# A change to a kernel

A Trainium2 kernel in raw Bass. Each change is traced through the code before it is run; then its result is given, and at the end why.

## The inputs

The reference program's inputs, by name, type and shape:

~~~text
x: float32 [8, 1024, 64]
adj: float32 [1024, 1024]
L0_gnn_H: float32 [1024, 64]
L0_gnn_W: float32 [64, 64]
L0_gnn_W_ind: float32 [64, 64]
L0_gnn_a_node: float32 [64]
L0_gnn_a_gn: float32 [64]
L0_gnn_a_ge: float32 [64]
L0_gnn_fcW: float32 [64, 128]
L0_gnn_fcb: float32 [128]
L0_gnn_av: float32 [128]
L1_gnn_node_embeddings: float32 [1024, 16]
L1_gnn_Wq: float32 [64, 64]
L1_gnn_bq: float32 [64]
L1_gnn_Wk: float32 [64, 64]
L1_gnn_bk: float32 [64]
L1_gnn_Wv: float32 [64, 64]
L2_gnn_embedding: float32 [1024, 16]
L2_gnn_weight: float32 [16, 3, 64, 64]
L2_gnn_bias: float32 [16, 64]
L3_gnn_net_params: float32 [8192]
~~~

## The kernel

This version passes the check below. Parts that the changes do not touch are left out, as marked.

~~~python
from contextlib import ExitStack
import concourse.bass as bass
from concourse import mybir
F32 = mybir.dt.float32
F32R = mybir.dt.float32r
BF16 = mybir.dt.bfloat16
I32 = mybir.dt.int32
ALU = mybir.AluOpType
ACT = mybir.ActivationFunctionType
AX = mybir.AxisListType
P = 128
B = 8
N = 1024
F = 64
E = 64
NT = N // P
BP = B // 2
BF = B * F
HALF = N // 2
# ... lines 20 to 25 left out
C_ID = 0
# ... lines 27 to 40 left out
W_FCB = W_FC + 2 * P
# ... lines 42 to 51 left out
def program(nc, x_nat, x_tr, adj_tr, h_nat, h_tr, consts, weights, w01, w2, emb_bias, out):
    ctx = ExitStack()
    with ctx:
        def sb(name, shape, dt=F32):
            return ctx.enter_context(nc.sbuf_tensor(name, shape, dt))
        stage_sems = []
        def sem(name):
            stage_sems.append(nc.alloc_semaphore(name))
            return stage_sems[-1]
# ... lines 61 to 64 left out
        PS = ctx.enter_context(nc.psum_tensor("PS", [P, 8, 512], F32))
        ADJH = sb("ADJH", [P, NT, N], F32R)
        ADJL = sb("ADJL", [P, NT, N], F32R)
        CN = sb("CN", [P, CW])
        WT = sb("WT", [P, WW])
        SLOT = NT * BF
# ... lines 71 to 83 left out
        ident = CN[:, C_ID:C_ID + P]
# ... lines 85 to 87 left out
        def wt(at, n, rows=P):
            return WT[0:rows, at:at + n]
        def tile(t):
            return slice(t * P, (t + 1) * P)
# ... lines 92 to 111 left out
        def norm_scales(dve, n, at=0):
# ... lines 113 to 121 left out
            dve.tensor_scalar(v, v, 1.0 / F, EPS, ALU.mult, ALU.add).then_inc(ln_var, 1)
# ... lines 123 to 192 left out
        consts_in, weights_in, xT_in, x_in, hT_in, hN_in, one_ready = (
            sem(s) for s in ("consts_in", "weights_in", "xT_in", "x_in", "hT_in", "hN_in", "one_ready"))
        adj_in = [sem(f"adj_in{i}") for i in range(4)]
        adjh_ready, adjl_ready, rest_seen, rest_ready, xwh_ready = (
            sem(s) for s in ("adjh_ready", "adjl_ready", "rest_seen", "rest_ready", "xwh_ready"))
        h_ready, h_out, xw_ready, xw_out = sem("h_ready"), sem("h_out"), sem("xw_ready"), sem("xw_out")
        hT_ready, hT_outA, hT_outD = sem("hT_ready"), sem("hT_outA"), sem("hT_outD")
        mask_ready, degB_ready, eff_ready, rank_ready = sem("mask_ready"), sem("degB_ready"), sem("eff_ready"), sem("rank_ready")
        rank_done = sem("rank_done")
        s_ready, s_copied, s_out, ex_max, ex_done = sem("s_ready"), sem("s_copied"), sem("s_out"), sem("ex_max"), sem("ex_done")
        hg_ready, hg_out = sem("hg_ready"), sem("hg_out")
        ind_ready, ind_scale, ind_out = sem("ind_ready"), sem("ind_scale"), sem("ind_out")
        et_ready, et_outA, et_outD = sem("et_ready"), sem("et_outA"), sem("et_outD")
        rz_ready, agg_ready, agg_out, aex_done, he_ready = (
            sem(s) for s in ("rz_ready", "agg_ready", "agg_out", "aex_done", "he_ready"))
        heT_ready, heT_out, fce_ready, the_done, se_ready, sm_ready, seB_ready, seB_out = (
            sem(s) for s in ("heT_ready", "heT_out", "fce_ready", "the_done", "se_ready", "sm_ready", "seB_ready", "seB_out"))
        zero_set, dstep, degT_ready, kq_ready, first_ready, sl = (
            sem(s) for s in ("zero_set", "dstep", "degT_ready", "kq_ready", "first_ready", "sl"))
        dn = [0]
        with nc.Block() as block:
# ... lines 214 to 234 left out
            def _(act):
# ... lines 236 to 243 left out
                for t in range(NT):
                    act.wait_ge(h_ready, t + 1)
                    act.activation(HP[:, t, :], PS[:, (2 * t) % 4, :], ACT.Copy, bias=1.0).then_inc(h_out, 1)
                    act.wait_ge(xw_ready, t + 1)
                    act.activation(XWH[:, t, :], PS[:, (2 * t + 1) % 4, :], ACT.Copy).then_inc(xwh_ready, 1)
                for q in range(BP):
                    act.wait_ge(hT_ready, 2 * q + 1)
                    act.activation(HT[:, q, 0:HALF], PS[:, 4 + (2 * q) % 4, :], ACT.Copy).then_inc(hT_outA, 1)
                    split_adj(q)
                for q in range(BP):
# ... lines 254 to 258 left out
                    if q >= 1:
                        act.wait_ge(ex_max, q)
                        act.activation(EX[:, q - 1, :], EX[:, q - 1, :], ACT.Exp, bias=nmx[:, q - 1:q],
                                       accum_out=Zs[:, q - 1:q]).then_inc(ex_done, 1)
                    split_adj(4 + q)
                act.wait_ge(ex_max, BP)
                act.activation(EX[:, 3, :], EX[:, 3, :], ACT.Exp, bias=nmx[:, 3:4],
                               accum_out=Zs[:, 3:4]).then_inc(ex_done, 1)
# ... lines 267 to 287 left out
                act.activation(AEX[:, :, :], AG[:, :, :], ACT.Exp, bias=CN[:, C_M1:C_M1 + 1]).then_inc(aex_done, 1)
# ... lines 289 to 295 left out
                for par in range(2):
                    act.activation(THE[:, par:BP:2, :], PS[:, 6 + par, 0:2 * P].rearrange("p (a c) -> p a c", c=P), ACT.Tanh,
                                   bias=wt(W_FCB, 1)).then_inc(the_done, 1)
# ... lines 299 to 304 left out
            def _(dve):
# ... lines 306 to 315 left out
                dve.tensor_scalar(limT, maskT, BIG, NEG, ALU.mult, ALU.add).then_inc(mask_ready, 1)
# ... lines 317 to 321 left out
                for q in range(BP):
                    dve.wait_ge(hT_ready, 2 * q + 2)
                    dve.tensor_copy(HT[:, q, HALF:N], PS[:, 4 + (2 * q + 1) % 4, :]).then_inc(hT_outD, 1)
# ... lines 325 to 329 left out
                for q in range(BP):
# ... lines 331 to 338 left out
                    dve.tensor_reduce(nmx[:, q:q + 1], EX[:, q, :], AX.X, ALU.max, negate=True).then_inc(ex_max, 1)
# ... lines 340 to 354 left out
                dve.scalar_tensor_tensor(degE[:, :], none[:, :], float(E), degH[:, :], ALU.mult, ALU.add).then_inc(degT_ready, 1)
# ... lines 356 to 360 left out
                dve.tensor_reduce(rest_max[:, NT:NT + 1], rest_max[:, 0:NT], AX.X, ALU.max).then_inc(rest_ready, 1)
# ... lines 362 to 375 left out
                dve.tensor_reduce(kq[:, :], kst[:, :], AX.X, ALU.add).then_inc(kq_ready, 1)
# ... lines 377 to 410 left out
            def _(pe):
# ... lines 412 to 421 left out
                for q in range(BP):
                    for half in range(2):
# ... lines 424 to 426 left out
                        pe.matmul(PS[:, 4 + u % 4, :], wt(W_H, P), XT[:, q, half * HALF:(half + 1) * HALF],
# ... lines 428 to 431 left out
                for half in range(2):
                    ins = pe.matmul(PS[:, half, :], CN[0:64, C_ONE:C_ONE + P], maskT[0:64, half * HALF:(half + 1) * HALF],
# ... lines 434 to 437 left out
                def node_scores(q):
                    for half in range(2):
# ... lines 440 to 442 left out
                        pe.matmul(PS[:, 4 + u % 4, :], wt(W_AN, P), HT[:, q, half * HALF:(half + 1) * HALF],
# ... lines 444 to 448 left out
                for half in range(2):
                    ins = pe.matmul(PS[:, 2 + half, :], CN[0:64, C_UP:C_UP + P], effT[0:64, half * HALF:(half + 1) * HALF],
                                    start=True, stop=True)
                ins.then_inc(rank_ready, 1)
                for t in range(NT):
                    for q in range(BP):
                        ins = pe.matmul(PS[:, 0, t * B + 2 * q:t * B + 2 * q + 2], HT[:, q, tile(t)], wt(W_GN, 2),
# ... lines 456 to 463 left out
                def industry(t):
# ... lines 465 to 471 left out
                    for m in range(NT):
                        pe.matmul(deg, ADJH[:, m, tile(t)], ONR[:, :], start=(m == 0), stop=False, skip_group_check=True)
                    with pe.If(rest > 0):
                        for m in range(NT):
                            pe.matmul(deg, ADJL[:, m, tile(t)], ONR[:, :], start=False, stop=False, skip_group_check=True)
# ... lines 477 to 479 left out
                for q in range(BP):
# ... lines 481 to 484 left out
                    for t in range(NT):
                        ins = pe.transpose(PS[:, 4 + 2 * (q % 2) + t // 4, (t % 4) * P:(t % 4 + 1) * P],
                                           EX[:, q, tile(t)], ident)
# ... lines 488 to 496 left out
                pe.transpose(PS[0:NT, 5, 0:P], degE[:, :], ident).then_inc(kq_ready, 1)
# ... lines 498 to 503 left out
                for a in range(2):
                    ins = pe.transpose(PS[:, 5, tile(a)], HE[:, 2 * a:2 * a + 2, :].rearrange("p a f -> p (a f)"), ident)
# ... lines 506 to 508 left out
                for q in range(BP):
                    ins = pe.matmul(PS[:, 6 + q % 2, tile(q // 2)], wt(W_FC + (q % 2) * P, P), HET[:, q // 2, :], start=True, stop=True)
                ins.then_inc(fce_ready, 1)
                pe.wait_ge(the_done, 2)
                for q in range(BP):
                    ins = pe.matmul(PS[:, 5, q:q + 1], THE[:, q, :], wt(W_AV, 1), start=True, stop=True)
# ... lines 515 to 536 left out
        sel_ready, small_ready, gath_ready, ts_ready, lg_ready, th_ready, xc_ready, be_ready, cc_ready = (
            sem(s) for s in ("sel_ready", "small_ready", "gath_ready", "ts_ready", "lg_ready", "th_ready",
                             "xc_ready", "be_ready", "cc_ready"))
        d_ready, m_ready, z_ready, e_ready, t_ready, wp_ready, wd_ready, zd_ready, acc_done, g_done, zq_step, z_init, agh_ready, agl_ready = (
            sem(s) for s in ("d_ready", "m_ready", "z_ready", "e_ready", "t_ready", "wp_ready", "wd_ready",
# ... lines 542 to 544 left out
        with nc.Block() as block:
# ... lines 546 to 551 left out
            def _(pe):
# ... lines 553 to 558 left out
                def gather(s):
                    pe.matmul(PS[:, s, :], SEL[:, s, :], AGH[:, :], start=True, stop=False, skip_group_check=True)
                    pe.matmul(PS[:, s, :], SEL[:, s, :], AGL[:, :], start=False, stop=True,
                              skip_group_check=True).then_inc(gath_ready, 1)
# ... lines 563 to 566 left out
                for t in range(NT):
# ... lines 568 to 570 left out
                    pe.matmul(acc, zero16[:, 0:P], zero16[:, :], start=True, stop=False, skip_group_check=True)
                    with pe.Fori(first[t], first[t + 1]) as j:
                        for s in range(PE_MIXED):
                            pe.wait_ge(m_ready, SLOTS * j + (s + 1))
                            pe.matmul(PS[:, s, :], ident, S0[:, s, :], start=False, stop=True,
                                      skip_group_check=True).then_inc(z_ready, 1)
                        pe.wait_ge(ts_ready, j + 1)
                        small(j + 1)
                        for s in range(SLOTS):
# ... lines 580 to 583 left out
                            pe.matmul(acc, ident, S0[:, s, :], start=False, stop=True,
                                      skip_group_check=True).then_inc(acc_done, 1)
                            gather(s)
            @block.vector
            def _(dve):
# ... lines 589 to 593 left out
                def small(j, tile_at):
                    dve.wait_ge(small_ready, j + 1)
                    dve.tensor_tensor(TS[:, :, :], PS[:, 4, 0:SLOTS * 17].rearrange("p (s c) -> p s c", c=17),
                                      HM[:, bass.ds(tile_at, 1), :].broadcast_to([P, SLOTS, 17]), ALU.add).then_inc(ts_ready, 1)
# ... lines 598 to 605 left out
                for t in range(NT):
# ... lines 607 to 610 left out
                    with dve.Fori(first[t], first[t + 1]) as j:
# ... lines 612 to 624 left out
                        def mixed(s):
                            dve.wait_ge(m_ready, SLOTS * j + (s + 1))
                            dve.tensor_tensor(S0[:, s, :], S0[:, s, :], PS[:, s, :], ALU.add).then_inc(zd_ready, 1)
# ... lines 628 to 638 left out
                        dve.tensor_reduce(ZQ[:, :], CC[:, :, :].rearrange("p s b -> p b s"), AX.X, ALU.add).then_inc(zq_step, 1)
                        elu(1)
                        dve.wait_ge(zq_step, 2 * j + 1)
                        dve.tensor_tensor(ZN[:, t % 2, :], ZN[:, t % 2, :], ZQ[:, :], ALU.add).then_inc(zq_step, 1)
# ... lines 643 to 652 left out
            def _(act):
                first = first_turns(act)
                act.activation(AGH[:, :], AGBD[:, :, :].rearrange("p b f -> p (b f)"), ACT.Copy).then_inc(agh_ready, 1)
                def small(j):
# ... lines 657 to 659 left out
                    act.activation(XC[:, :, :], LG[:, :, :], ACT.Exp).then_inc(xc_ready, 1)
                    act.wait_ge(th_ready, j + 1)
                    act.activation(BE[:, :, :], TH[:, :, :], ACT.Copy, scale=0.5, bias=0.5).then_inc(be_ready, 1)
                small(0)
                for t in range(NT):
                    with act.Fori(first[t], first[t + 1]) as j:
                        for s in range(SLOTS):
                            if s < PE_MIXED:
                                act.wait_ge(z_ready, PE_MIXED * j + (s + 1))
                            else:
                                act.wait_ge(zd_ready, (SLOTS - PE_MIXED) * j + (s - PE_MIXED + 1))
                            act.activation(S1[:, s, :], (PS if s < PE_MIXED else S0)[:, s, :], ACT.Exp,
                                           bias=CN[:, C_M1:C_M1 + 1]).then_inc(e_ready, 1)
# ... lines 673 to 675 left out
                    for b in range(B):
                        c = slice(b * F, (b + 1) * F)
                        ins = act.activation(GN[:, t, c], PS[:, 5 + t % 2, c], ACT.Copy, bias=-1.0, scale=ZN[:, t % 2, b:b + 1])
# ... lines 679 to 699 left out
        X1 = node_major(3)
# ... lines 701 to 703 left out
        th_diff, gT_r, iT_r, gT_o, iT_o, fc_ready, tn_done, av_done, kap_ready, gx_ready, kap_scaled, ig_scaled, ig_ready = (
            sem(s) for s in ("th_diff", "gT_r", "iT_r", "gT_o", "iT_o", "fc_ready", "tn_done", "av_done", "kap_ready",
                             "gx_ready", "kap_scaled", "ig_scaled", "ig_ready"))
        xr_ready, x1_centredP, x1_centredD, x1_doneP, x1_doneD = (
            sem(s) for s in ("xr_ready", "x1_centredP", "x1_centredD", "x1_doneP", "x1_doneD"))
        def x1_norm(engine, q, half):
            c = slice(4 * half, 4 * half + 4)
            return norm_apply(engine, X1[:, c, tile(q)], 2 * NT * q + 8 * half, 4, 2)
        with nc.Block() as block:
            @block.vector
            def _(dve):
# ... lines 715 to 720 left out
                for q in range(BP):
                    if q + 1 < BP:
                        difference(2 * q + 2)
                    x = X1[:, :, tile(q)]
                    dve.wait_ge(kap_ready, q + 1)
                    dve.tensor_scalar(KP[:, q, :, :], KP[:, q, :, :], 0.5, 0.5, ALU.mult, ALU.add).then_inc(kap_scaled, 1)
# ... lines 727 to 732 left out
                    dve.tensor_tensor(x, x, GN[:, :, tile(q)], ALU.add).then_inc(xr_ready, 1)
                    dve.wait_ge(xr_ready, q + 1)
                    first = 2 * NT * q
                    norm_stats(dve, lambda i: X1[:, (i - first) // 2, (2 * q + i % 2) * F:(2 * q + i % 2 + 1) * F],
# ... lines 737 to 746 left out
            def _(pool):
# ... lines 748 to 754 left out
                for q in range(BP):
                    pool.wait_ge(iT_r, q + 1)
                    pool.tensor_tensor(X1[:, :, tile(q)], IND[:, :, tile(q)], GN[:, :, tile(q)], ALU.subtract).then_inc(ig_ready, 1)
                    pool.wait_ge(gT_r, q + 1)
                    pool.wait_ge(ig_ready, q + 1)
                    pool.tensor_tensor(GN[:, :, tile(q)], GN[:, :, tile(q)], XN[:, :, tile(q)], ALU.add).then_inc(gx_ready, 1)
# ... lines 761 to 765 left out
            def _(act):
                def features_out(q):
                    for ready, dst, bank, done in ((gT_r, q % 2, 0, gT_o), (iT_r, 2 + q % 2, 2, iT_o)):
                        act.wait_ge(ready, q + 1)
                        if q >= 2:
                            act.wait_ge(fc_ready, 8 * (q - 1))
                        act.activation(FT[:, dst, :], PS[:, bank:bank + 2, :].rearrange("p a c -> p (a c)"), ACT.Copy).then_inc(done, 1)
# ... lines 773 to 777 left out
                for b in range(B):
                    if b >= 2:
                        act.wait_ge(av_done, b - 1)
                    for v in range(4 * b, 4 * b + 4):
                        act.wait_ge(fc_ready, v + 1)
                        half = v % 2
                        act.activation(TNH[:, (v // 2) % 4, half * HALF:(half + 1) * HALF], PS[:, 4 + v % HRING, :], ACT.Tanh,
                                       bias=wt(W_FCB, 1)).then_inc(tn_done, 1)
# ... lines 786 to 791 left out
            def _(pe):
                def turn(q):
                    if q >= 1:
                        pe.wait_ge(gT_o, q)
                    for t in range(NT):
                        ins = pe.transpose(PS[:, t // 4, (t % 4) * P:(t % 4 + 1) * P], GN[:, t, tile(q)], ident)
# ... lines 798 to 800 left out
                    for t in range(NT):
                        ins = pe.transpose(PS[:, 2 + t // 4, (t % 4) * P:(t % 4 + 1) * P], IND[:, t, tile(q)], ident)
                    ins.then_inc(iT_r, 1)
                def hidden(b):
                    q = b // 2
                    for v in range(4 * b, 4 * b + 4):
# ... lines 807 to 810 left out
                        pe.matmul(PS[:, 4 + v % HRING, :], wt(W_FC + (b % 2) * P, P),
                                  FT[:, (2 if w else 0) + q % 2, half * HALF:(half + 1) * HALF],
                                  start=True, stop=True).then_inc(fc_ready, 1)
                def score(b):
                    pe.wait_ge(th_diff, b + 1)
                    for t in range(NT):
                        at = b // 2 * 2 * NT + 2 * t + b % 2
                        ins = pe.matmul(PS[:, 7, at:at + 1], TNH[:, (2 * b + 1) % 4, tile(t)], wt(W_AV, 1), start=True, stop=True)
# ... lines 819 to 823 left out
                        turn(b // 2 + 1)
                    if b >= 1:
                        score(b - 1)
                score(B - 1)
        free_semaphores()
        X1T = feature_major(0)
        VH = rounded("VH", 5 * SLOT, [P, NT, BF])
        VL = rounded("VL", 6 * SLOT, [P, NT, BF])
        AV = node_major(1)
        KT = [arena[:, 4 * SLOT + i * N:4 * SLOT + (i + 1) * N] for i in range(2)]
        QT = [arena[:, 4 * SLOT + (2 + i) * N:4 * SLOT + (3 + i) * N] for i in range(2)]
        RING = 4
# ... lines 836 to 866 stand in the diff
                rest = pe.value_load(has_rest[0:1, 0:1], min_val=0, max_val=1)
                for t in range(NT):
                    if t >= 4:
                        pe.wait_ge(xT1_outD if t % 2 else xT1_outA, (t - 4) // 2 + 1)
                    for q in range(BP):
                        ins = pe.transpose(PS[:, t % 4, tile(q)], X1[:, t, tile(q)], ident)
                    ins.then_inc(xT1_ready, 1)
                pe.wait_ge(xT1_outA, 4)
                pe.wait_ge(xT1_outD, 4)
                for t in range(NT):
                    if t >= 2:
                        pe.wait_ge(v_out, t - 1)
                    for q in range(BP):
                        ins = pe.matmul(PS[:, 4 + t % 2, tile(q)], X1T[:, q, tile(t)], wt(W_V, P), start=True, stop=True)
                    ins.then_inc(v_ready, 1)
                for t in range(NT):
                    if t >= 2:
# ... lines 884 to 952 stand in the diff
                for t in range(0, NT, 2):
                    act.wait_ge(xT1_ready, t + 1)
                    act.activation(X1T[:, :, tile(t)], PS[:, t % 4, :].rearrange("p (q c) -> p q c", c=P), ACT.Copy).then_inc(xT1_outA, 1)
                for t in range(NT):
                    act.wait_ge(v_ready, t + 1)
                    act.activation(VH[:, t, :], PS[:, 4 + t % 2, :], ACT.Copy).then_inc(v_h, 1)
                for t in range(0, NT, 2):
# ... lines 960 to 974 stand in the diff
                projected("Q", 0, q_ready, QT, W_BQ, q_out)
                for i in range(PAIRS):
                    q, m = i // NT, i % NT
                    if m == LAG and q >= 1:
                        sums_out(q - 1)
                    if i >= RING:
# ... lines 981 to 988 stand in the diff
                        projected("Q", q + 1, q_ready, QT, W_BQ, q_out)
                sums_out(BP - 1)
            @block.gpsimd
            def _(pool):
                def scaled_values(i):
                    q, m = i // NT, i % NT
                    if i == 0:
                        pool.wait_ge(av1_outA, 4)
                        pool.wait_ge(av1_outD, 4)
                    pool.wait_ge(rz1_ready, i + 1)
                    if i >= RING:
                        pool.wait_ge(pv_done, i - RING + 1)
                    pool.tensor_tensor(AVN[:, i % RING, :, :], groups(AV[:, m, tile(q)]), spread(RZ[:, i, :]),
                                       ALU.mult).then_inc(avn_ready, 1)
                def apply_norm(q, k):
                    half, x = k % 2, X1[:, (k % 2) * 4:(k % 2) * 4 + 4, tile(q)]
# ... lines 1005 to 1014 left out
                for i in range(PAIRS):
# ... lines 1016 to 1019 left out
                for k in range(4):
                    apply_norm(BP - 2, k)
                apply_norm(BP - 1, 0)
                apply_norm(BP - 1, 2)
            @block.vector
            def _(dve):
                for t in range(1, NT, 2):
                    dve.wait_ge(xT1_ready, t + 1)
                    dve.tensor_copy(X1T[:, :, tile(t)], PS[:, t % 4, :].rearrange("p (q c) -> p q c", c=P)).then_inc(xT1_outD, 1)
                for t in range(NT):
                    dve.wait_ge(v_h, t + 1)
                    dve.tensor_tensor(VL[:, t, :], PS[:, 4 + t % 2, :], bits(VH[:, t, :]), ALU.subtract).then_inc(v_out, 1)
# ... lines 1032 to 1043 stand in the diff
                def norm_pair(q):
                    norm_scales(dve, 2 * NT, 2 * NT * q)
# ... lines 1046 to 1061 stand in the diff
                        if m == 0:
                            statistics(q - 2, 3)
# ... lines 1064 to 1072 stand in the diff
                dve.wait_ge(centredD, 1)
                dve.wait_ge(ln_rstd, 2 * BP)
                scale().then_inc(x2_doneD, 1)
        X2 = node_major(3)
        XA = node_major(4)
        XX = sb("XX", [P, B, 2, F])
        ZH = rounded("ZH", 5 * SLOT, [P, NT, BF])
        ZL = rounded("ZL", 6 * SLOT, [P, NT, BF])
        XG = node_major(1)
        X3 = node_major(0)
        W01F = arena[:, 0:D * F]
        W2F = arena[:, D * F:2 * D * F]
# ... lines 1085 to 1092 left out
        w_in, wh_ready, wl_ready, bo_ready, bo_out, init_done = (
            sem(s) for s in ("w_in", "wh_ready", "wl_ready", "bo_ready", "bo_out", "init_done"))
        z_h, z_l, a1_ready, a1_outA, a1_outD, a2_ready, a2_out = (
            sem(s) for s in ("z_h", "z_l", "a1_ready", "a1_outA", "a1_outD", "a2_ready", "a2_out"))
        kT_ready, k2_h, k2_l, gs_h, gs_l, gT_ready, g2_out, y_ready, acc_step, x3_done = (
            sem(s) for s in ("kT_ready", "k2_h", "k2_l", "gs_h", "gs_l", "gT_ready", "g2_out", "y_ready", "acc_step", "x3_done"))
        n_h, n_l, xx_ready, sy_ready, sy_added, x3_sum, x3_centred = (
            sem(s) for s in ("n_h", "n_l", "xx_ready", "sy_ready", "sy_added", "x3_sum", "x3_centred"))
# ... lines 1101 to 1109 left out
        def turn_round(t):
            return rounds.index((t, None))
        def product_round(t, j):
            return rounds.index((t, j))
        with nc.Block() as block:
# ... lines 1115 to 1120 left out
            def _(pool):
# ... lines 1122 to 1129 left out
                for t in range(NT):
                    pool.tensor_tensor(groups(X3[:, t, :]), groups(X2[:, t, :]),
                                       BO[:, t:t + 1, :].broadcast_to([P, B, F]), ALU.add).then_inc(init_done, 1)
# ... lines 1133 to 1144 left out
                for t in range(NT):
                    if t + 1 < NT:
                        low_parts(t + 1)
                    for j in range(4):
                        x = X3[:, t, (j // 2) * 4 * F:(j // 2 + 1) * 4 * F]
                        for d in range(DS):
# ... lines 1151 to 1154 left out
                            pool.tensor_tensor(x, x, SY[:, n % 4, :], ALU.add).then_inc(sy_added, 1)
# ... lines 1156 to 1220 left out
            def _(dve):
# ... lines 1222 to 1241 left out
                def statistics(t):
                    dve.wait_ge(acc_step, (DH - DS) * 4 * (t + 1))
                    dve.wait_ge(sy_added, DS * 4 * (t + 1))
                    dve.tensor_tensor(X3[:, t, :], X3[:, t, :], YD[t % 2], ALU.add).then_inc(x3_sum, 1)
                    dve.wait_ge(x3_sum, t + 1)
                    norm_stats(dve, lambda i: X3[:, t, (i - B * t) * F:(i - B * t + 1) * F], range(B * t, B * t + B))
# ... lines 1248 to 1254 left out
                for t in range(NT):
                    for j in range(4):
# ... lines 1257 to 1262 left out
                        for d in range(DH - DS):
# ... lines 1264 to 1267 left out
                            else:
                                dve.wait_ge(acc_step, steps)
                                ins = dve.scalar_tensor_tensor(acc, y, WT[:, e:e + 1], acc, ALU.mult, ALU.add)
                            ins.then_inc(acc_step, 1)
                            steps += 1
                        if t >= 1 and j == 0:
                            statistics(t - 1)
# ... lines 1275 to 1279 left out
                statistics(NT - 1)
# ... lines 1281 to 1284 left out
            def _(pe):
# ... lines 1286 to 1302 left out
                def banks_free(rnd):
                    if rnd < 2:
                        return
                    t, j = rounds[rnd - 2]
                    if j is None:
                        pe.wait_ge(k2_l, 2 * t + 2)
                        pe.wait_ge(g2_out, 2 * t + 2)
                    else:
                        pe.wait_ge(acc_step, (DH - DS) * (4 * t + j + 1))
                        pe.wait_ge(sy_ready, DS * (4 * t + j + 1))
                def turn(t):
                    at = 4 * (turn_round(t) % 2)
                    banks_free(turn_round(t))
                    pe.wait_ge(xx_ready, 2 * t + 2)
                    for b in range(B):
                        ins = pe.transpose(PS[:, at + b // 4, tile(b % 4)], XX[:, b, :, :].rearrange("p k f -> p (k f)"), ident)
                    ins.then_inc(kT_ready, 1)
                    pe.wait_ge(gs_l, t + 1)
                    for b in range(B):
                        ins = pe.transpose(PS[:, at + 2 + b // 4, tile(b % 4)], GS[:, t % 2, b, :, :].rearrange("p k f -> p (k f)"), ident)
                    ins.then_inc(gT_ready, 1)
                def products(t, j):
                    g, dh = j // 2, j % 2
                    at = 4 * (product_round(t, j) % 2)
                    banks_free(product_round(t, j))
                    pe.wait_ge(k2_l, 2 * t + g + 1)
                    pe.wait_ge(g2_out, 2 * t + g + 1)
                    c = slice(dh * DH * F, (dh + 1) * DH * F)
# ... lines 1331 to 1347 left out
        lt_ready, lt_out, z_r, z1_h, z1_l, z2_out, x4_centredP, x4_centredD, x4_doneP, x4_doneD, stored = (
            sem(s) for s in ("lt_ready", "lt_out", "z_r", "z1_h", "z1_l", "z2_out", "x4_centredP", "x4_centredD",
                             "x4_doneP", "x4_doneD", "stored"))
        NB = 2 * BP
        with nc.Block() as block:
# ... lines 1353 to 1360 left out
            def _(pe):
                rest = pe.value_load(has_rest[0:1, 0:1], min_val=0, max_val=1)
                def spread_nodes(u):
# ... lines 1364 to 1366 left out
                    for half in range(2):
                        c = slice(half * HALF, (half + 1) * HALF)
# ... lines 1369 to 1371 left out
                        for m in range(NT):
                            pe.matmul(acc, NH[:, m, tile(q)], ADJH[:, m, c], start=(m == 0), stop=False, skip_group_check=True)
                        with pe.If(rest > 0):
                            for m in range(NT):
                                pe.matmul(acc, NH[:, m, tile(q)], ADJL[:, m, c], start=False, stop=False, skip_group_check=True)
                        for m in range(NT):
                            ins = pe.matmul(acc, NL[:, m, tile(q)], ADJH[:, m, c], start=False, stop=(m == NT - 1), skip_group_check=True)
                        ins.then_inc(lt_ready, 1)
                def features(u):
# ... lines 1381 to 1384 left out
                    elif u >= BP + 2:
                        pe.wait_ge(z2_out, u - 1 - BP)
                    for t in range(NT):
                        ins = pe.matmul(PS[:, 4 + 2 * (u % 2) + t // 4, (t % 4) * P:(t % 4 + 1) * P], LT[:, u % 4, tile(t)],
                                        wt(W_L3 + layer * P, P), start=True, stop=True)
# ... lines 1390 to 1422 left out
            def _(dve):
# ... lines 1424 to 1427 left out
                for q in range(BP):
                    dve.wait_ge(z_r, BP + q + 1)
                    dve.scalar_tensor_tensor(X4[:, :, tile(q)], product(BP + q), 0.0, X3[:, :, tile(q)],
                                             ALU.max, ALU.add).then_inc(z2_out, 1)
# ... lines 1432 to 1501 left out
~~~

## The check

Each version is built for the chip and then run in the instruction-level simulator with its race detector on. The run must end, and the outputs must be finite and agree with the reference within bounds. A version can fail by a data race, a semaphore race, a deadlock, NaN or inf, wrong values, a read of memory that it has not written, or a refusal by the build. The simulator fills memory that was never written with NaN and refuses most reads of bytes that still belong to an earlier tile. The race detector takes semaphore waits and drains, with what follows from them, as order. Queue order serves between TensorE's matmuls and transposes, except in the row-tile case below; on another engine it does not order a compute instruction's write after an earlier compute instruction's read, whatever the distance. It also counts as data races, when nothing orders them, two engines on one PSUM bank and 32-partition quadrant, reads included; two matmuls from different row tiles of one tiling mode into one bank and quadrant; and two Pool instructions in which different Q7 cores both read or both write the same 16 partitions, the cores being counted from each operand's start partition. A wait on an engine's compute instruction covers its earlier compute instructions. Most reads of SBUF or PSUM bytes last written under another tensor's name are refused, padding included.

## Change 1, to the kernel above

~~~diff
--- before.py
+++ after.py
@@ -836,31 +836,39 @@
         EF = [arena[:, at * SLOT + j * N:at * SLOT + (j + 1) * N] for at in (2, 5) for j in range(4)]
         OT = [arena[:, 6 * SLOT + i * N:6 * SLOT + (i + 1) * N] for i in range(2)]
         PAIRS = BP * NT
+        NMH = sb("NMH", [P, RING, 2, 2])
         NMX = sb("NMX", [P, PAIRS, 2])
+        ZH2 = sb("ZH2", [P, RING, 2, 2])
         ZZ = sb("ZZ", [P, PAIRS, 2])
         RZ = sb("RZ", [P, PAIRS, 2])
         AVN = sb("AVN", [P, RING, 2, F])
         xT1_ready, xT1_outA, xT1_outD, v_ready, v_h, v_out, av1_ready, av1_outA, av1_outD = (
             sem(s) for s in ("xT1_ready", "xT1_outA", "xT1_outD", "v_ready", "v_h", "v_out", "av1_ready", "av1_outA", "av1_outD"))
-        k_ready, k_out, q_ready, q_out, s1_ready, max_ready, p_ready = (
-            sem(s) for s in ("k_ready", "k_out", "q_ready", "q_out", "s1_ready", "max_ready", "p_ready"))
+        k_ready, k_out, q_ready, q_out, s1_ready, half_max, max_ready, p_ready, z_ready = (
+            sem(s) for s in ("k_ready", "k_out", "q_ready", "q_out", "s1_ready", "half_max", "max_ready", "p_ready", "zz_ready"))
         rz1_ready, avn_ready, pv_done, o_copied, oT_ready, o_out, centred, centredD, x2_done, x2_doneD = (
             sem(s) for s in ("rz1_ready", "avn_ready", "pv_done", "o_copied", "oT_ready", "o_out",
                              "centred", "centredD", "x2_done", "x2_doneD"))
         LAG = 2
-        fills = [("K", 0), ("Q", 0)]
+        fills = [(kind, 0, half) for kind in "KQ" for half in range(2)]
+        frees = list(fills)
         for i in range(PAIRS):
-            fills += [("S", 2 * i), ("S", 2 * i + 1)]
-            if i % NT == 2 and i // NT + 1 < BP:
-                fills.append(("K", i // NT + 1))
-            if i % NT == 4 and i // NT + 1 < BP:
-                fills.append(("Q", i // NT + 1))
-            if i % NT == 3 and i // NT >= 1:
-                fills.append(("T", i // NT - 1))
-        fills.append(("T", BP - 1))
-        def banks(kind, i):
-            at = 2 * (fills.index((kind, i)) % 3)
-            return PS[:, at:at + 2, :]
+            q, m = i // NT, i % NT
+            fills += [("S", 2 * i + par, half) for half in range(2) for par in range(2)]
+            frees += [("S", 2 * i + par, half) for par in range(2) for half in range(2)]
+            if m in (2, 4) and q + 1 < BP:
+                fills += [("KQ"[m // 2 - 1], q + 1, half) for half in range(2)]
+                frees += [("KQ"[m // 2 - 1], q + 1, half) for half in range(2)]
+            if m == 3 and q >= 1:
+                fills += [("T", q - 1, half) for half in range(2)]
+                frees += [("T", q - 1, half) for half in range(2)]
+        fills += [("T", BP - 1, half) for half in range(2)]
+        IN_RING = 6
+        bank_of = {}
+        for k, unit in enumerate(fills):
+            bank_of[unit] = k if k < IN_RING else bank_of[frees[k - IN_RING]]
+        def bank(kind, i, half):
+            return PS[:, bank_of[(kind, i, half)], :]
         with nc.Block() as block:
             @block.tensor
             def _(pe):
@@ -884,69 +892,70 @@
                         pe.wait_ge(av1_outD if t % 2 else av1_outA, t // 2)
                     adjacent(pe, rest, t, PS[:, 6 + t % 2, :], lambda m: VH[:, m, :], lambda m: VL[:, m, :],
                              None if t else (v_h, v_out, 0)).then_inc(av1_ready, 1)
-                def banks_free(kind, i):
-                    at = fills.index((kind, i))
-                    if at >= 3:
-                        was, j = fills[at - 3]
-                        pe.wait_ge({"K": k_out, "Q": q_out, "S": p_ready, "T": o_out}[was], j + 1)
+                def bank_free(kind, i, half):
+                    at = fills.index((kind, i, half))
+                    if at >= IN_RING:
+                        was, j, part = frees[at - IN_RING]
+                        if was == "S":
+                            pe.wait_ge(p_ready, 2 * j + part + 1)
+                        else:
+                            pe.wait_ge({"K": k_out, "Q": q_out, "T": o_out}[was], 2 * j + part + 1)
                 def project(kind, q, at, ready):
-                    banks_free(kind, q)
                     for half in range(2):
-                        ins = pe.matmul(banks(kind, q)[:, half, :], wt(at, P), X1T[:, q, half * HALF:(half + 1) * HALF],
-                                        start=True, stop=True)
-                    ins.then_inc(ready, 1)
-                def scores(i):
+                        bank_free(kind, q, half)
+                        pe.matmul(bank(kind, q, half), wt(at, P), X1T[:, q, half * HALF:(half + 1) * HALF],
+                                  start=True, stop=True).then_inc(ready, 1)
+                def scores(i, half):
                     q, m = i // NT, i % NT
-                    if m == 0:
-                        pe.wait_ge(k_out, q + 1)
-                        pe.wait_ge(q_out, q + 1)
-                    for half in range(2):
-                        c = slice(half * HALF, (half + 1) * HALF)
-                        for par in range(2):
-                            if half == 0:
-                                banks_free("S", 2 * i + par)
-                            r = slice(64 * par, 64 * par + 64)
-                            ins = pe.matmul(banks("S", 2 * i + par)[:, half, :], KT[q % 2][r, tile(m)], QT[q % 2][r, c],
-                                            start=True, stop=True)
-                            if half == 1:
-                                ins.then_inc(s1_ready, 1)
-                def values(i):
+                    if m == 0 and half == 0:
+                        pe.wait_ge(k_out, 2 * q + 2)
+                        pe.wait_ge(q_out, 2 * q + 2)
+                    for par in range(2):
+                        bank_free("S", 2 * i + par, half)
+                    for par in range(2):
+                        r = slice(64 * par, 64 * par + 64)
+                        ins = pe.matmul(bank("S", 2 * i + par, half), KT[q % 2][r, tile(m)],
+                                        QT[q % 2][r, half * HALF:(half + 1) * HALF], start=True, stop=True)
+                        ins.then_inc(s1_ready, 1)
+                def values(i, half):
                     q, m = i // NT, i % NT
-                    pe.wait_ge(avn_ready, i + 1)
-                    if m == 0:
-                        if q >= 1:
-                            pe.wait_ge(o_copied, q)
-                        else:
+                    if half == 0:
+                        pe.wait_ge(avn_ready, i + 1)
+                        if i == 0:
                             pe.wait_ge(av1_outA, 4)
                             pe.wait_ge(av1_outD, 4)
+                        elif m == 0:
+                            pe.wait_ge(o_copied, q)
+                    for par in range(2):
+                        r = slice(64 * par, 64 * par + 64)
+                        ins = pe.matmul(PS[r, 6 + half, :], AVN[:, i % RING, par, :],
+                                        EF[2 * (i % RING) + par][:, half * HALF:(half + 1) * HALF],
+                                        start=(m == 0), stop=(m == NT - 1), skip_group_check=True)
+                    if half == 1:
+                        ins.then_inc(pv_done, 1)
+                def turn_back(q):
+                    pe.wait_ge(o_copied, q + 1)
                     for half in range(2):
-                        c = slice(half * HALF, (half + 1) * HALF)
-                        for par in range(2):
-                            r = slice(64 * par, 64 * par + 64)
-                            ins = pe.matmul(PS[r, 6 + half, :], AVN[:, i % RING, par, :], EF[2 * (i % RING) + par][:, c],
-                                            start=(m == 0), stop=(m == NT - 1), skip_group_check=True)
-                    ins.then_inc(pv_done, 1)
-                def turn_back(q):
-                    banks_free("T", q)
-                    pe.wait_ge(o_copied, q + 1)
-                    back = banks("T", q)
-                    for t in range(NT):
-                        ins = pe.transpose(back[:, t // 4, (t % 4) * P:(t % 4 + 1) * P], OT[q % 2][:, tile(t)], ident)
-                    ins.then_inc(oT_ready, 1)
+                        bank_free("T", q, half)
+                        for t in range(4):
+                            ins = pe.transpose(bank("T", q, half)[:, tile(t)], OT[q % 2][:, tile(4 * half + t)], ident)
+                        ins.then_inc(oT_ready, 1)
                 project("K", 0, W_K, k_ready)
                 project("Q", 0, W_Q, q_ready)
                 for i in range(PAIRS + LAG):
                     q, m = i // NT, i % NT
+                    for half in range(2):
+                        if i < PAIRS:
+                            scores(i, half)
+                        if i >= LAG:
+                            values(i - LAG, half)
                     if i < PAIRS:
-                        scores(i)
                         if m == 2 and q + 1 < BP:
                             project("K", q + 1, W_K, k_ready)
                         if m == 4 and q + 1 < BP:
                             project("Q", q + 1, W_Q, q_ready)
-                    if i >= LAG:
-                        values(i - LAG)
-                    if i < PAIRS and m == 3 and q >= 1:
-                        turn_back(q - 1)
+                        if m == 3 and q >= 1:
+                            turn_back(q - 1)
                 turn_back(BP - 1)
             @block.scalar
             def _(act):
@@ -960,15 +969,16 @@
                     act.wait_ge(av1_ready, t + 1)
                     act.activation(AV[:, t, :], PS[:, 6, :], ACT.Copy).then_inc(av1_outA, 1)
                 def projected(kind, q, ready, dst, at, done):
-                    act.wait_ge(ready, q + 1)
                     if q >= 2:
-                        act.wait_ge(s1_ready, 2 * NT * (q - 1))
-                    act.activation(dst[q % 2], banks(kind, q).rearrange("p a c -> p (a c)"), ACT.Identity,
-                                   bias=wt(at, 1)).then_inc(done, 1)
+                        act.wait_ge(s1_ready, 4 * NT * (q - 1))
+                    for half in range(2):
+                        act.wait_ge(ready, 2 * q + half + 1)
+                        act.activation(dst[q % 2][:, half * HALF:(half + 1) * HALF], bank(kind, q, half), ACT.Identity,
+                                       bias=wt(at, 1)).then_inc(done, 1)
                 def sums_out(q):
                     act.wait_ge(pv_done, NT * (q + 1))
                     if q >= 2:
-                        act.wait_ge(oT_ready, q - 1)
+                        act.wait_ge(oT_ready, 2 * (q - 1))
                     act.activation(OT[q % 2], PS[:, 6:8, :].rearrange("p a c -> p (a c)"), ACT.Copy).then_inc(o_copied, 1)
                 act.wait_ge(av1_ready, NT)
                 projected("K", 0, k_ready, KT, W_BK, k_out)
@@ -981,8 +991,10 @@
                         act.wait_ge(pv_done, i - RING + 1)
                     for par in range(2):
                         act.wait_ge(max_ready, 2 * i + par + 1)
-                        act.activation(EF[2 * (i % RING) + par], banks("S", 2 * i + par).rearrange("p a c -> p (a c)"), ACT.Exp,
-                                       bias=NMX[:, i, par:par + 1], accum_out=ZZ[:, i, par:par + 1]).then_inc(p_ready, 1)
+                        for half in range(2):
+                            act.activation(EF[2 * (i % RING) + par][:, half * HALF:(half + 1) * HALF], bank("S", 2 * i + par, half),
+                                           ACT.Exp, bias=NMX[:, i, par:par + 1],
+                                           accum_out=ZH2[:, i % RING, par, half:half + 1]).then_inc(p_ready, 1)
                     if m == 2 and q + 1 < BP:
                         projected("K", q + 1, k_ready, KT, W_BK, k_out)
                     if m == 4 and q + 1 < BP:
@@ -1032,12 +1044,13 @@
                 for t in range(1, NT, 2):
                     dve.wait_ge(av1_ready, t + 1)
                     dve.tensor_copy(AV[:, t, :], PS[:, 7, :]).then_inc(av1_outD, 1)
-                def residual(q):
-                    dve.wait_ge(oT_ready, q + 1)
-                    dve.scalar_tensor_tensor(X1[:, :, tile(q)], banks("T", q).rearrange("p a (t c) -> p (a t) c", c=P), 0.0,
-                                             X1[:, :, tile(q)], ALU.max, ALU.add).then_inc(o_out, 1)
+                def residual(q, half):
+                    dve.wait_ge(oT_ready, 2 * q + half + 1)
+                    x = X1[:, 4 * half:4 * half + 4, tile(q)]
+                    dve.scalar_tensor_tensor(x, bank("T", q, half).rearrange("p (t c) -> p t c", c=P), 0.0, x,
+                                             ALU.max, ALU.add).then_inc(o_out, 1)
                 def statistics(q, part):
-                    dve.wait_ge(o_out, q + 1)
+                    dve.wait_ge(o_out, 2 * q + part // 2 + 1)
                     first = 2 * NT * q
                     norm_stats(dve, lambda i: X1[:, (i - first) // 2, (2 * q + i % 2) * F:(2 * q + i % 2 + 1) * F],
                                range(first + 4 * part, first + 4 * part + 4))
@@ -1046,16 +1059,24 @@
                 for i in range(PAIRS + 1):
                     q, m = i // NT, i % NT
                     if i < PAIRS:
-                        for par in range(2):
-                            dve.wait_ge(s1_ready, 2 * i + par + 1)
-                            dve.tensor_reduce(NMX[:, i, par:par + 1], banks("S", 2 * i + par), AX.XY, ALU.max,
-                                              negate=True).then_inc(max_ready, 1)
+                        for half in range(2):
+                            for par in range(2):
+                                dve.wait_ge(s1_ready, 4 * i + 2 * half + par + 1)
+                                dve.tensor_reduce(NMH[:, i % RING, par, half:half + 1], bank("S", 2 * i + par, half), AX.X, ALU.max,
+                                                  negate=True).then_inc(half_max, 1)
+                                if half == 1:
+                                    dve.wait_ge(half_max, 4 * i + 3 + par)
+                                    dve.tensor_tensor(NMX[:, i, par:par + 1], NMH[:, i % RING, par, 0:1], NMH[:, i % RING, par, 1:2],
+                                                      ALU.min).then_inc(max_ready, 1)
                     if i >= 1:
-                        dve.wait_ge(p_ready, 2 * i)
+                        dve.wait_ge(p_ready, 4 * i)
+                        dve.tensor_tensor(ZZ[:, i - 1, :], ZH2[:, (i - 1) % RING, :, 0], ZH2[:, (i - 1) % RING, :, 1], ALU.add).then_inc(z_ready, 1)
+                        dve.wait_ge(z_ready, i)
                         dve.reciprocal(RZ[:, i - 1, :], ZZ[:, i - 1, :]).then_inc(rz1_ready, 1)
                     if i < PAIRS and q >= 1:
                         if m == 4:
-                            residual(q - 1)
+                            residual(q - 1, 0)
+                            residual(q - 1, 1)
                         if m >= 5:
                             statistics(q - 1, m - 5)
                     if q >= 2:
@@ -1064,9 +1085,10 @@
                         if m == 1:
                             norm_pair(q - 2)
                 norm_pair(BP - 2)
-                residual(BP - 1)
-                for part in range(4):
-                    statistics(BP - 1, part)
+                for half in range(2):
+                    residual(BP - 1, half)
+                    statistics(BP - 1, 2 * half)
+                    statistics(BP - 1, 2 * half + 1)
                 norm_pair(BP - 1)
                 centre, scale = norm_apply(dve, X1[:, 4:8, tile(BP - 1)], 2 * NT * (BP - 1) + 8, 4, 2)
                 centre().then_inc(centredD, 1)
~~~

### Trace

1. The diff, hunk by hunk.
- Declarations: adds NMH and ZH2 `[P, RING, 2, 2]` and semaphores `half_max` and `z_ready` (named "zz_ready"). `fills` now lists half units and `frees` is a second list. `bank_of` maps units onto PSUM banks 0 to 5.
- PE: `bank_free`, `project`, `scores`, `values` and `turn_back` work per half. Scores and values interleave, and projections come after values.
- ACT `projected`, `sums_out`: per-half copies, with new counts on `s1_ready` and `oT_ready`.
- ACT exp: two activations per par, sums into ZH2, `p_ready` four per i.
- DVE `residual`, `statistics`: per half, `o_out` two per q.
- DVE loop: four reduces into NMH, a min into NMX, and an add of ZH2 into ZZ before the reciprocal.
- DVE tail: residual and statistics alternate by half.

2. Bank map, first trips. K0 takes banks 0 and 1, Q0 takes 2 and 3, S(0,0) takes 4, S(1,0) takes 5. k=6, S(0,1), takes frees[0], bank 0. k=7, S(1,1), takes bank 1. S(2,0) and S(3,0) take 2 and 3. S(2,1) takes frees[4]=S(0,0), bank 4. S(3,1) takes frees[5]=S(0,1), bank 0. S(4,0) takes frees[6]=S(1,0), bank 5. S(5,0) takes bank 1. `frees` permutes `fills` only inside one i, so index k-6 always names an assigned unit, and each unit is inherited at most once.

3. Does `bank_free` wait for the unit that held that bank? For S it waits `p_ready` at `2 * j + part + 1`, with j = 2i+par. ACT issues par outer and half inner, so (par, half) of i is increment 4i+2par+half+1, the same number. K, Q and T use `2 * j + part + 1`, and their producers increment once per half in order. The DVE reduces of the bank precede the exp through `max_ready`. The inherited bank is clear of both readers.

4. Who used the banks before this ring? Banks 0 to 3 held the X1 transposes, covered by `pe.wait_ge(xT1_outA, 4)` and `xT1_outD`. Banks 4 and 5 held V. The first `adjacent` call receives `(v_h, v_out, 0)`, whose body is left out. The old ring also put its first S unit in banks 4 and 5 at this point, and V must be complete for a product over all m. The first values wait for `av1_outA`/`av1_outD` at 4 before banks 6 and 7.

5. Row tiles: the two par matmuls use rows 0-63 and 64-127. Could they meet in one bank? Within a half they go to different units and banks. Across time, bank 5 passes from S(1,0) to S(4,0), row tile 64 to row tile 0. The `p_ready` wait reaches back through ACT and DVE to the first matmul. Both par waits precede both matmuls. `values` uses all 128 rows, writing banks 6 and 7 at partitions 0-63 and 64-127, so its `start` clears touch separate quadrants, as the Trainium skill's PSUM page defines the zero region.

6. DVE counts. PE increments `s1_ready` by half then par; DVE waits `4 * i + 2 * half + par + 1`, which matches. `half_max` after reduce (half 1, par) is 4i+3+par, the value awaited. For i=31, par=1 both are 128. min of the two negated maxima is the negated maximum. The operands are `[P,1]` in SBUF, legal for VectorE; the reduce reads one PSUM bank.

7. NMH reuse: the min of i reads slot i%4, and the reduce of i+4 writes it on the same engine, where queue order does not serve. DVE in iteration i+1 waits `p_ready` at 4(i+1). Those exps follow ACT waits on `max_ready` up to 2i+2, incremented by the mins. That closes it three iterations early.

8. ZH2: the exp of i+4 overwrites what the DVE add of i read. ACT waits `pv_done` at i+1 when i+4 >= RING. Its chain is values(i), `avn_ready` i+1, `rz1_ready` i+1, reciprocal, `z_ready` i+1, the add. In the other direction DVE waits `p_ready` at 4i before adding slot (i-1)%4, all four columns written by then. `dve.wait_ge(z_ready, i)` covers the add into ZZ before the reciprocal.

9. Deadlock in an ordinary trip, i=5 region: PE does scores(i,0), values(i-2,0), scores(i,1), values(i-2,1). scores(i,1) needs at most the exps of i-1, whose scores are already issued. values(i-2) needs avn i-2, from DVE iteration i-1, which needs scores(i-1) and exps of i-2. ACT for i-1 needs `pv_done` i-4, done at PE trip i-3. There is no cycle.

10. Trips with fills. At i=10, values(8,0) waits `o_copied` 1; ACT's `sums_out(0)` comes before its exps of 10 and needs `pv_done` 8, met at trip 9. At i=11, T(0) takes the K2 banks, freed after ACT's exps of 10, independent of trip 11. At i=12, project Q2 takes T(0)'s banks and waits `o_out` 1 and 2. DVE reaches both residuals in iteration 12 after maxes 12, whose scores PE has already issued, and `oT_ready` came at trip 11. In q=3, S(58,0) and S(59,0) inherit T(2), freed in DVE iteration 28, before trip 29. The last T inherits i=30 exps. Every needed event lies earlier. The Pool loop is partly left out; its visible needs after i=0 are `rz1_ready` and `pv_done`, which fit.

11. KT/QT: `projected` at q=2 waits `s1_ready` 32, all scores of q=0; at q=3, 64. Scores wait `k_out` and `q_out` at 2q+2, both halves. OT at q=2 waits `oT_ready` 2, both halves of turn_back(0); at q=3, 4.

12. EF: its halves cover columns 0-511 and 512-1023. `pv_done` sits on the last matmul of half 1; TensorE matmuls complete in order by the Trainium skill's tensor-engine page, so half 0 reads are covered. Banks 6 and 7 are copied after 8(q+1) and refilled only after `o_copied` q.

13. Residual: T half holds node tiles 4half to 4half+3, and x is `X1[:, 4 * half:4 * half + 4, tile(q)]`, [P,4,128] on both sides. `statistics` part 0 or 1 reads tiles 0-3 and waits 2q+1; parts 2 and 3 wait 2q+2. In the tail each part runs after its own residual, in the same order of i.

14. Names and space: "zz_ready" and "half_max" collide with no printed name, and `banks` has no printed caller left. The tensors grow by 64 bytes each per partition; the total cannot be formed. The Pool `apply_norm` body is left out.

15. The riskiest new accesses are reuse of the ZH2 and NMH slots, closed by `act.wait_ge(pv_done, i - RING + 1)` and `dve.wait_ge(p_ready, 4 * i)`, and the reordered bank ring, closed by `pe.wait_ge(p_ready, 2 * j + part + 1)`. No fault stands in the printed lines; the forecast is a pass.

Verdict before the run: it passes the check (chance of passing: 88 in 100).

### Result

The version passed the check. It also gave the right result on a Trainium2 chip.

## Why change 1 passed

A near version deadlocked:

~~~text
DeadlockException: Deadlock detected!
simulate(): machine quiescent with 22 timeline(s) still parked — deadlock:
  core 0 I-4650: parked on SemWait { wait: SyncWait { sync_type: semaphore, id: 126, ant_name: Some("o_out"), wait_mode: sem_ge_imm, wait_value: Some(2), wait_reg: None }, receive_overhead_ns: 29 }
  core 0 I-5104: parked on SemWait { wait: SyncWait { sync_type: semaphore, id: 114, ant_name: Some("q_ready"), wait_mode: sem_ge_imm, wait_value: Some(6), wait_reg: None }, receive_overhead_ns: 8 }
[cut]
~~~

From that version to this one:

~~~diff
--- before.py
+++ after.py
@@ -1075,6 +1075,7 @@
                         dve.reciprocal(RZ[:, i - 1, :], ZZ[:, i - 1, :]).then_inc(rz1_ready, 1)
                     if i < PAIRS and q >= 1:
-                        if m in (4, 5):
-                            residual(q - 1, m - 4)
+                        if m == 4:
+                            residual(q - 1, 0)
+                            residual(q - 1, 1)
                         if m >= 5:
                             statistics(q - 1, m - 5)
~~~

It could most easily have broken in trip 12. By the code, `fills` holds T(0) at indices 58 and 59 and Q(2) at 64 and 65. With `IN_RING = 6`, Q(2)'s halves therefore inherit T(0)'s two banks, and `bank_free` makes PE wait for `o_out` 1 and then 2. Only the two `residual` halves supply those counts.

Here both run under `if m == 4:`, in DVE iteration 12. They come after the maxima of i=12, whose scores PE issues before `project("Q", q + 1, W_Q, q_ready)`. `residual(q - 1, 1)` therefore keeps the wait satisfiable.

The near version used `if m in (4, 5):` with `residual(q - 1, m - 4)`, which moves half 1 to DVE iteration 13. DVE must first pass `s1_ready` 53, but PE has issued scores only up to 52 and is parked in front of half 1 of Q(2).

The message fits. A wait for `o_out` at 2 is parked, and so is one for `q_ready` at 6, which is ACT's `2 * q + half + 1` with q=2 and half=1. The instruction ids carry no engine names, so likely I-4650 is PE and I-5104 is ACT. DVE's own wait would be in the cut part. The deciding rule is a cyclic wait, read from the code and agreeing with the message.

The trace in hindsight. The forecast was right. Step 10 decided it: it found that Q2 "takes T(0)'s banks and waits `o_out` 1 and 2" and placed both residuals in iteration 12. Recounting gives the same indices, and also T(2) at 132 and 133, inherited at 138 and 139. Step 1 is wrong in one detail: `sums_out` still copies banks 6 and 7 in one activation, and only `projected` copies per half. Nothing rests on that detail. Step 15 names slot reuse and the ring order as riskiest and leaves out the residual placement, though step 10 had closed it. Steps 4, 10 and 14 rested partly on left-out lines: the body of `adjacent`, the Pool loop, and the space total with `apply_norm`. The pass settles those doubts for the checker, and the chip run gave the right result.

To carry over. When a bank ring is split into half units, compute which unit each fill inherits. Then check that the instruction releasing it does not stand, on its own engine, behind a wait for work that the filling engine issues only after that fill.
